# A change to a kernel

A Trainium2 kernel in raw Bass. Each change is traced through the code before it is run; then its result is given, and at the end why.

## The inputs

From the reference program:

~~~python
kernel_name = 'mk_conv_seq_d1_conv_nchw256_r4_248427'
_drawn_inputs = setup_inputs
def setup_inputs(seed: int=0):
    np.random.seed(seed)
    _w = jnp.asarray
    def _rec_inputs():
        import jax
        import jax.numpy as jnp
        _gk = jax.random.key(seed)
        x = 7.22e-05 + 1 * jax.random.normal(jax.random.fold_in(_gk, 1), (8, 64, 16, 16), jnp.float32)
        return x
    x = _rec_inputs()
    def _L0_conv_setup():
        import jax, jax.numpy as jnp
        import numpy as np
        EPS = 1e-05
        GROUPS = 32
        def group_norm(x, w, b):
            B, C, H, W = x.shape
            g = GROUPS
            xr = x.reshape(B, g, C // g, H * W)
            mean = xr.mean(axis=(2, 3), keepdims=True)
            var = xr.var(axis=(2, 3), keepdims=True)
            h = ((xr - mean) / jnp.sqrt(var + EPS)).reshape(B, C, H, W)
            return h * w[None, :, None, None] + b[None, :, None, None]
        key = jax.random.key(seed)
        ks = jax.random.split(key, 7)
        B, C, H, W = (8, 64, 16, 16)
        d = C // 8
        x = jax.random.normal(ks[0], (B, C, H, W), dtype=jnp.float32)
        norm_w = 1.0 + 0.1 * jax.random.normal(ks[1], (C,), dtype=jnp.float32)
        norm_b = 0.1 * jax.random.normal(ks[2], (C,), dtype=jnp.float32)
        s = 1.0 / np.sqrt(C)
        Wq = jax.random.normal(ks[3], (d, C), dtype=jnp.float32) * s
        Wk = jax.random.normal(ks[4], (d, C), dtype=jnp.float32) * s
        Wv = jax.random.normal(ks[5], (C, C), dtype=jnp.float32) * s
        Wproj = jax.random.normal(ks[6], (C, C), dtype=jnp.float32) * s
        gamma = jnp.full((1,), 0.5, dtype=jnp.float32)
        return {'x': x, 'norm_w': norm_w, 'norm_b': norm_b, 'Wq': Wq, 'Wk': Wk, 'Wv': Wv, 'Wproj': Wproj, 'gamma': gamma}
    _L0_conv_all = _L0_conv_setup()
    _L0_conv_in = {k: v for k, v in _L0_conv_all.items() if k in ('norm_w', 'norm_b', 'Wq', 'Wk', 'Wv', 'Wproj', 'gamma')}
    del _L0_conv_all
    return {'x': x, 'L0_conv_norm_w': _L0_conv_in['norm_w'], 'L0_conv_norm_b': _L0_conv_in['norm_b'], 'L0_conv_Wq': _L0_conv_in['Wq'], 'L0_conv_Wk': _L0_conv_in['Wk'], 'L0_conv_Wv': _L0_conv_in['Wv'], 'L0_conv_Wproj': _L0_conv_in['Wproj'], 'L0_conv_gamma': _L0_conv_in['gamma']}
def setup_inputs(seed=0):
    import zlib
    import numpy as np
    out = dict(_drawn_inputs(seed))
    spreads = {}
    factors = {'L0_conv_norm_w': 2.878}
    for name, (base, spread) in spreads.items():
        noise = np.random.default_rng([zlib.crc32(name.encode()), seed]).standard_normal(out[name].shape)
        drawn = base * np.exp(spread * noise) if base else spread * noise
        out[name] = jnp.asarray(drawn.astype(out[name].dtype))
    for name, factor in factors.items():
        out[name] = (out[name] * factor).astype(out[name].dtype)
    return out
~~~

## The kernel

This version passes the check below.

~~~python
from contextlib import ExitStack
import concourse.bass as bass
from concourse import mybir
ALU = mybir.AluOpType
ACT = mybir.ActivationFunctionType
AX_X = mybir.AxisListType.X
F32 = mybir.dt.float32
F32R = mybir.dt.float32r
BF16 = mybir.dt.bfloat16
B, C, HH, WW = 8, 64, 16, 16
N = HH * WW
GROUPS = 32
CPG = C // GROUPS
D = C // 8
EPS = 1e-5
SCALE = float(D) ** -0.5
P = 128
PAIRS = B // 2
QUADS = B // 4
PARTS = 4
ROWS = PARTS * D
NH = N // P
NORM_W, NORM_B, GAMMA, QMASK, KMASK = range(5)
WQ = KMASK + 1
WK = WQ + 2 * ROWS
WV = WK + 2 * ROWS
WPROJ = WV + P
PACK_COLS = WPROJ + P
WARM = (3968, 640, 1536, 512, 1024)
def build_attention(nc, x, pack, out):
    x_pairs = x.rearrange("(j s) c n -> j (s c) n", s=2)
    out_pairs = out.rearrange("(j s) c n -> j (s c) n", s=2)
    with ExitStack() as ctx:
        def sb(name, shape, dt=F32):
            return ctx.enter_context(nc.sbuf_tensor(name, shape, dt))
        def bank(name):
            return ctx.enter_context(nc.psum_tensor(name, [P, 512], F32))
        def sem(name):
            return ctx.enter_context(nc.semaphore(name))
        X = sb("X", [P, PAIRS, N])
        par = sb("par", [P, PACK_COLS])
        zeros = sb("zeros", [P, 512], BF16)
        neg_half_g = sb("neg_half_g", [P, P])
        ident = sb("ident", [P, P])
        exponent = sb("exponent", [P, 2])
        warm_exp = sb("warm_exp", [P, 1])
        stats = sb("stats", [P, PAIRS, 6])
        mv = sb("mv", [P, PAIRS, 2])
        dev = sb("dev", [P, PAIRS])
        dev2 = sb("dev2", [P, PAIRS])
        var = sb("var", [P, PAIRS])
        negm_w = sb("negm_w", [P, PAIRS])
        rstd = sb("rstd", [P, PAIRS])
        mul = sb("mul", [P, PAIRS])
        add = sb("add", [P, PAIRS])
        H = sb("H", [P, PAIRS, N])
        WU = sb("WU", [P, P])
        QKhi = sb("QKhi", [P, QUADS, 2 * N], F32R)
        Qs = sb("Qs", [P, QUADS, N], F32R)
        Ks = sb("Ks", [P, QUADS, N], F32R)
        WQS = sb("WQS", [P, 2 * ROWS])
        U = sb("U", [P, PAIRS, NH, P])
        negmax = sb("negmax", [P, B, NH])
        den = sb("den", [P, B, NH])
        rec = sb("rec", [P, B, NH])
        E = sb("E", [P, B, NH, N])
        A = sb("A", [P, B, NH, N])
        AT = sb("AT", [P, B, NH, N])
        Y = sb("Y", [P, PAIRS, N])
        bank_t = [bank("t0"), bank("t1")]
        bank_q, bank_k = bank_t
        bank_s = [bank(f"s{i}") for i in range(4)]
        bank_u = bank("bank_u")
        bank_o = bank("bank_o")
        bank_gn = [bank_s[3], bank_s[2]]
        bank_m = bank_o
        last = PAIRS - 1
        outputs = [(p, slice(0, N), (bank_o, bank_u)[p % 2]) for p in range(last)]
        outputs += [(last, slice(0, P), bank_u), (last, slice(P, N), bank_o)]
        x_in = [sem(f"x_in{j}") for j in range(PAIRS)]
        par_in = sem("par_in")
        zeros_set, neg_g_set, ident_set = sem("zeros_set"), sem("neg_g_set"), sem("ident_set")
        exponent_set, wq_scaled, pool_chain = sem("exponent_set"), sem("wq_scaled"), sem("pool_chain")
        stats_done, mv_done, group_stats = sem("stats_done"), sem("mv_done"), sem("group_stats")
        dev_done, dev2_done, var_done, negm_w_done = sem("dev_done"), sem("dev2_done"), sem("var_done"), sem("negm_w_done")
        rstd_done, mul_done, add_done = sem("rstd_done"), sem("mul_done"), sem("add_done")
        h_dve, h_act = sem("h_dve"), sem("h_act")
        wu_ready, wu_kept = sem("wu_ready"), sem("wu_kept")
        qk_ready, qk_high, qk_stacked = sem("qk_ready"), sem("qk_high"), sem("qk_stacked")
        u_ready, u_kept = sem("u_ready"), sem("u_kept")
        s_ready, max_done, exp_done = sem("s_ready"), sem("max_done"), sem("exp_done")
        rec_done, normed = sem("rec_done"), sem("normed")
        turned, at_even, at_odd = sem("turned"), sem("at_even"), sem("at_odd")
        pv_ready = sem("pv_ready")
        y_done, y_out = sem("y_done"), sem("y_out")
        block = ctx.enter_context(nc.Block())
        @block.sync
        def _(sp):
            for j in (0, 2):
                sp.dma_start(X[:, j, :], x_pairs[j]).then_inc(x_in[j], 16)
            for j in range(last):
                sp.wait_ge(y_done, j + 1)
                sp.dma_start(out_pairs[j], Y[:, j, :]).then_inc(y_out, 16)
            for h in range(NH):
                tokens = slice(h * P, (h + 1) * P)
                sp.wait_ge(y_done, PAIRS + h)
                sp.dma_start(out_pairs[last][:, tokens], Y[:, last, tokens]).then_inc(y_out, 16)
            sp.wait_ge(y_out, 16 * (last + NH))
        @block.gpsimd
        def _(pool):
            nc.gpsimd.memset(ident[:], 0.0).then_inc(pool_chain, 1)
            nc.gpsimd.memset(neg_half_g[:], -1.0 / CPG).then_inc(pool_chain, 1)
            pool.wait_ge(pool_chain, 1)
            nc.gpsimd.affine_select(out=ident[:], in_=ident[:], compare_op=ALU.not_equal, fill=1.0, base=0,
                                    pattern=[[-1, P]], channel_multiplier=1).then_inc(ident_set, 1)
            blocks = neg_half_g[:].rearrange("p (g c) -> p g c", c=CPG)
            pool.wait_ge(pool_chain, 2)
            nc.gpsimd.affine_select(out=blocks, in_=blocks, compare_op=ALU.is_ge, fill=0.0, base=0,
                                    pattern=[[-CPG, P // CPG], [0, CPG]], channel_multiplier=1).then_inc(pool_chain, 1)
            pool.wait_ge(pool_chain, 3)
            nc.gpsimd.affine_select(out=blocks, in_=blocks, compare_op=ALU.is_ge, fill=0.0, base=CPG - 1,
                                    pattern=[[CPG, P // CPG], [0, CPG]], channel_multiplier=-1).then_inc(neg_g_set, 1)
            nc.gpsimd.memset(exponent[:], -0.5).then_inc(exponent_set, 1)
            pool.wait_ge(par_in, 16)
            nc.gpsimd.tensor_scalar(WQS[:], par[:, WQ:WQ + 2 * ROWS], SCALE, None, ALU.mult).then_inc(wq_scaled, 1)
            pool.wait_ge(exponent_set, 1)
            for q in range(QUADS):
                two = slice(2 * q, 2 * q + 2)
                pool.wait_ge(var_done, q + 1)
                nc.gpsimd.tensor_tensor(rstd[:, two], var[:, two], exponent[:], ALU.pow).then_inc(rstd_done, 1)
        @block.scalar
        def _(act):
            for j in (1, 3):
                act.dma_start(X[:, j, :], x_pairs[j]).then_inc(x_in[j], 16)
            act.dma_start(par[:], pack).then_inc(par_in, 16)
            act.wait_ge(zeros_set, 1)
            nc.scalar.activation(warm_exp[:], zeros[:, 0:1], ACT.Exp)
            def keep_high(q, t):
                act.wait_ge(qk_ready, 2 * q + t + 1)
                nc.scalar.copy(QKhi[:, q, t * N:(t + 1) * N], (bank_q, bank_k)[t][:, 0:N]).then_inc(qk_high, 1)
            def norm_odd(q):
                j = 2 * q + 1
                act.wait_ge(mul_done, q + 1)
                act.wait_ge(add_done, 2 * q + 1)
                act.wait_ge(x_in[j], 16)
                nc.scalar.activation(H[:, j, :], X[:, j, :], ACT.Identity, bias=add[:, j:j + 1],
                                     scale=mul[:, j:j + 1]).then_inc(h_act, 1)
            def keep_u(q):
                act.wait_ge(u_ready, q + 1)
                nc.scalar.copy(U[:, 2 * q:2 * q + 2, :, :].rearrange("p j h c -> p (j h c)"), bank_u[:]).then_inc(u_kept, 1)
            def exps(b):
                act.wait_ge(max_done, b + 1)
                for h in range(NH):
                    nc.scalar.activation(E[:, b, h, :], bank_s[b % 4][:, h * N:(h + 1) * N], ACT.Exp,
                                         bias=negmax[:, b, h:h + 1], accum_out=den[:, b, h:h + 1]).then_inc(exp_done, 1)
            def keep_turned(b):
                act.wait_ge(turned, b + 1)
                nc.scalar.copy(AT[:, b, :, :].rearrange("p m n -> p (m n)"),
                               bank_t[b % 2][:]).then_inc((at_even, at_odd)[b % 2], 1)
            def keep_wu():
                act.wait_ge(wu_ready, 1)
                nc.scalar.activation(WU[:], bank_m[:, 0:P], ACT.Copy,
                                     scale=par[:, GAMMA:GAMMA + 1]).then_inc(wu_kept, 1)
            norm_odd(0)
            keep_wu()
            norm_odd(1)
            keep_high(0, 0)
            keep_high(0, 1)
            keep_u(0)
            keep_high(1, 0)
            exps(0)
            keep_high(1, 1)
            exps(1)
            keep_u(1)
            for b in range(2, B):
                exps(b)
                keep_turned(b - 2)
            keep_turned(B - 2)
        @block.vector
        def _(dve):
            nc.vector.memset(zeros[:], 0.0).then_inc(zeros_set, 1)
            def channel_stats(q):
                for j in (2 * q, 2 * q + 1):
                    dve.wait_ge(x_in[j], 16)
                    nc.vector.bn_stats(stats[:, j, :], X[:, j, :]).then_inc(stats_done, 1)
                for j in (2 * q, 2 * q + 1):
                    dve.wait_ge(stats_done, j + 1)
                    nc.vector.bn_aggr(mv[:, j, :], stats[:, j, :]).then_inc(mv_done, 1)
            def group_var(q):
                two = slice(2 * q, 2 * q + 2)
                dve.wait_ge(group_stats, q + 1)
                neg = bank_gn[q][:, 0:4].rearrange("p (j t) -> p t j", t=2)
                nc.vector.tensor_tensor(dev[:, two], neg[:, 0, :], mv[:, two, 0], ALU.add).then_inc(dev_done, 1)
                dve.wait_ge(dev_done, q + 1)
                nc.vector.tensor_tensor(dev2[:, two], dev[:, two], dev[:, two], ALU.mult).then_inc(dev2_done, 1)
                dve.wait_ge(dev2_done, q + 1)
                nc.vector.scalar_tensor_tensor(out=var[:, two], in0=dev2[:, two], scalar=EPS, in1=neg[:, 1, :],
                                               op0=ALU.add, op1=ALU.subtract).then_inc(var_done, 1)
                if q == 0:
                    dve.wait_ge(par_in, 16)
                nc.vector.tensor_scalar(negm_w[:, two], neg[:, 0, :], par[:, NORM_W:NORM_W + 1], None,
                                        ALU.mult).then_inc(negm_w_done, 1)
            def affine(q):
                j = 2 * q
                dve.wait_ge(rstd_done, q + 1)
                nc.vector.tensor_scalar(mul[:, j:j + 2], rstd[:, j:j + 2], par[:, NORM_W:NORM_W + 1], None,
                                        ALU.mult).then_inc(mul_done, 1)
                dve.wait_ge(negm_w_done, q + 1)
                for i in (1, 0):
                    nc.vector.tensor_scalar(add[:, j + i:j + i + 1], negm_w[:, j + i:j + i + 1],
                                            rstd[:, j + i:j + i + 1], par[:, NORM_B:NORM_B + 1], ALU.mult,
                                            ALU.add).then_inc(add_done, 1)
                dve.wait_ge(mul_done, q + 1)
                dve.wait_ge(add_done, 2 * q + 2)
                nc.vector.tensor_scalar(H[:, j, :], X[:, j, :], mul[:, j:j + 1], add[:, j:j + 1], ALU.mult,
                                        ALU.add).then_inc(h_dve, 1)
            def stack(q):
                for t, (dst, src, mask) in enumerate(((Qs, bank_q, QMASK), (Ks, bank_k, KMASK))):
                    dve.wait_ge(qk_high, 2 * q + t + 1)
                    nc.vector.scalar_tensor_tensor(out=dst[:, q, :], in0=QKhi[:, q, t * N:(t + 1) * N].bitcast(F32),
                                                   scalar=par[:, mask:mask + 1], in1=src[:, 0:N],
                                                   op0=ALU.mult, op1=ALU.add).then_inc(qk_stacked, 1)
            def row_max(b):
                dve.wait_ge(s_ready, b + 1)
                nc.vector.tensor_reduce(negmax[:, b, :], bank_s[b % 4][:].rearrange("p (h m) -> p h m", h=NH),
                                        AX_X, ALU.max, negate=True).then_inc(max_done, 1)
            def reciprocal(b):
                dve.wait_ge(exp_done, NH * (b + 1))
                nc.vector.reciprocal(rec[:, b, :], den[:, b, :]).then_inc(rec_done, 1)
            def normalize(b):
                dve.wait_ge(rec_done, b + 1)
                for h in range(NH):
                    nc.vector.tensor_scalar(A[:, b, h, :], E[:, b, h, :], rec[:, b, h:h + 1], None,
                                            ALU.mult).then_inc(normed, 1)
            def keep_turned(b):
                dve.wait_ge(turned, b + 1)
                nc.vector.tensor_copy(AT[:, b, :, :].rearrange("p m n -> p (m n)"), bank_t[b % 2][:]).then_inc(at_odd, 1)
            def residual(n):
                p, tokens, bank = outputs[n]
                dve.wait_ge(pv_ready, n + 1)
                nc.vector.tensor_tensor(Y[:, p, tokens], bank[:, tokens], X[:, p, tokens],
                                        ALU.add).then_inc(y_done, 1)
            channel_stats(0)
            channel_stats(1)
            group_var(0)
            group_var(1)
            affine(0)
            affine(1)
            stack(0)
            row_max(0)
            row_max(1)
            stack(1)
            for b in range(B):
                reciprocal(b)
                if b + 2 < B:
                    row_max(b + 2)
                normalize(b)
                if b % 2 == 1 and b >= 5:
                    residual(b // 2 - 2)
            residual(last - 1)
            keep_turned(B - 1)
            for h in range(NH):
                residual(last + h)
        @block.tensor
        def _(pe):
            pe.wait_ge(zeros_set, 1)
            def keep_warm(stage, bank):
                left = WARM[stage]
                while left > 0:
                    n = min(left, 512)
                    nc.tensor.matmul(bank[:, 0:n], zeros[:, 0:P], zeros[:, 0:n], start=True, stop=True)
                    left -= n
            def weights_u():
                pe.wait_ge(par_in, 16)
                nc.tensor.matmul(bank_m[:, 0:P], par[:, WV:WV + P], par[:, WPROJ:WPROJ + P], start=True,
                                 stop=True).then_inc(wu_ready, 1)
            def group_stats_of(q):
                if q == 0:
                    pe.wait_ge(neg_g_set, 1)
                pe.wait_ge(mv_done, 2 * q + 2)
                nc.tensor.matmul(bank_gn[q][:, 0:4], neg_half_g[:],
                                 mv[:, 2 * q:2 * q + 2, :].rearrange("p j t -> p (j t)"), start=True,
                                 stop=True).then_inc(group_stats, 1)
            def project_qk(q):
                if q == 0:
                    pe.wait_ge(wq_scaled, 1)
                pe.wait_ge(h_dve, q + 1)
                pe.wait_ge(h_act, q + 1)
                if q >= 1:
                    pe.wait_ge(qk_stacked, 2 * q)
                for dst, w in ((bank_q, WQS[:]), (bank_k, par[:, WK:WK + 2 * ROWS])):
                    for i, j in enumerate((2 * q, 2 * q + 1)):
                        mm = nc.tensor.matmul(dst[2 * ROWS * i:2 * ROWS * (i + 1), 0:N], w, H[:, j, :], start=True, stop=True)
                    mm.then_inc(qk_ready, 1)
            def project_u(q):
                if q == 0:
                    pe.wait_ge(wu_kept, 1)
                else:
                    pe.wait_ge(u_kept, q)
                for i, j in enumerate((2 * q, 2 * q + 1)):
                    for h in range(NH):
                        k = (i * NH + h) * P
                        mm = nc.tensor.matmul(bank_u[:, k:k + P], H[:, j, h * P:(h + 1) * P], WU[:], start=True,
                                              stop=True)
                mm.then_inc(u_ready, 1)
            def scores_by_query(p):
                if p % 2 == 0:
                    pe.wait_ge(qk_stacked, p + 2)
                for b in (2 * p, 2 * p + 1):
                    if p >= 2:
                        pe.wait_ge(exp_done, NH * (b - 3))
                    r = ROWS * (b % 4)
                    for h in range(NH):
                        mm = nc.tensor.matmul(bank_s[b % 4][:, h * N:(h + 1) * N],
                                              Qs[r:r + ROWS, b // 4, h * P:(h + 1) * P], Ks[r:r + ROWS, b // 4, :],
                                              start=True, stop=True)
                    mm.then_inc(s_ready, 1)
            def turn_attention(b):
                if b == 0:
                    pe.wait_ge(ident_set, 1)
                    pe.wait_ge(qk_stacked, 2 * QUADS)
                if b >= 2:
                    pe.wait_ge((at_even, at_odd)[b % 2], b // 2)
                for h in range(NH):
                    pe.wait_ge(normed, NH * b + h + 1)
                    for m in range(NH):
                        mm = nc.tensor.transpose(bank_t[b % 2][:, m * N + h * P:m * N + (h + 1) * P],
                                                 A[:, b, h, m * P:(m + 1) * P], ident[:])
                mm.then_inc(turned, 1)
            def weigh_values(n):
                p, tokens, bank = outputs[n]
                pe.wait_ge(at_even, p + 1)
                pe.wait_ge(at_odd, p + 1)
                if p % 2 == 0:
                    pe.wait_ge(u_kept, p // 2 + 1)
                if n == 0:
                    pe.wait_ge(wu_kept, 1)
                if n == 1:
                    pe.wait_ge(u_kept, QUADS)
                if n >= 2:
                    pe.wait_ge(y_done, n - 1)
                for m in range(NH):
                    for i in range(2):
                        mm = nc.tensor.matmul(bank[i * C:(i + 1) * C, tokens], U[:, p, m, i * C:(i + 1) * C],
                                              AT[:, 2 * p + i, m, tokens], start=(m == 0), stop=(m == NH - 1))
                mm.then_inc(pv_ready, 1)
            keep_warm(0, bank_s[0])
            group_stats_of(0)
            keep_warm(1, bank_s[0])
            group_stats_of(1)
            keep_warm(2, bank_s[0])
            weights_u()
            project_qk(0)
            project_u(0)
            keep_warm(3, bank_s[0])
            scores_by_query(0)
            project_qk(1)
            project_u(1)
            scores_by_query(1)
            for p in range(PAIRS):
                if p + 2 < PAIRS:
                    scores_by_query(p + 2)
                turn_attention(2 * p)
                if p >= 1:
                    weigh_values(p - 1)
                turn_attention(2 * p + 1)
            for h in range(NH):
                weigh_values(last + h)
def pack_parameters(norm_w, norm_b, Wq, Wk, Wv, Wproj, gamma, np):
    pack = np.zeros((P, PACK_COLS), np.float32)
    part = (np.arange(P) % ROWS) // D
    pack[:, QMASK] = np.where(part >= 2, -1.0, 0.0)
    pack[:, KMASK] = np.where(part % 2 == 1, -1.0, 0.0)
    for s in range(2):
        rows = slice(s * C, (s + 1) * C)
        pack[rows, NORM_W], pack[rows, NORM_B] = norm_w, norm_b
        for part in range(PARTS):
            k = s * ROWS + part * D
            pack[rows, WQ + k:WQ + k + D] = Wq.T
            pack[rows, WK + k:WK + k + D] = Wk.T
        pack[rows, WV + s * C:WV + (s + 1) * C] = Wv
        pack[rows, WPROJ + s * C:WPROJ + (s + 1) * C] = Wproj.T
    pack[:, GAMMA] = gamma[0]
    return pack
def kernel(x, L0_conv_norm_w, L0_conv_norm_b, L0_conv_Wq, L0_conv_Wk, L0_conv_Wv, L0_conv_Wproj, L0_conv_gamma):
    import numpy as np
    import concourse.bacc as bacc
    from concourse.bass_utils import run_bass_kernel_spmd
    x = np.ascontiguousarray(x).reshape(B, C, N)
    pack = pack_parameters(*(np.asarray(v) for v in (L0_conv_norm_w, L0_conv_norm_b, L0_conv_Wq, L0_conv_Wk,
                                                      L0_conv_Wv, L0_conv_Wproj, L0_conv_gamma)), np)
    nc = bacc.Bacc("TRN2", target_bir_lowering=False, num_devices=1)
    arrays = {"x_dram": x, "pack_dram": pack}
    args = [nc.dram_tensor(name, v.shape, F32, kind="ExternalInput").ap() for name, v in arrays.items()]
    out = nc.dram_tensor("out_dram", (B, C, N), F32, kind="ExternalOutput").ap()
    build_attention(nc, *args, out)
    got = run_bass_kernel_spmd(nc, [arrays], core_ids=[0])
    return got.results[0]["out_dram"].reshape(B, C, HH, WW)
~~~

## The check

Each version is built for the chip and then run in the instruction-level simulator with its race detector on. The run must end, and the outputs must be finite and agree with the reference within bounds. A version can fail by a data race, a semaphore race, a deadlock, NaN or inf, wrong values, a read of memory that it has not written, or a refusal by the build. The simulator fills memory that was never written with NaN and refuses most reads of bytes that still belong to an earlier tile.

## Change 1, to the kernel above

~~~diff
--- before.py
+++ after.py
@@ -27,6 +27,7 @@
 WPROJ = WV + P
 PACK_COLS = WPROJ + P
 WARM = (3968, 640, 1536, 512, 1024)
+COPIED_BY_DVE = (2, 5, 7)
 def build_attention(nc, x, pack, out):
     x_pairs = x.rearrange("(j s) c n -> j (s c) n", s=2)
     out_pairs = out.rearrange("(j s) c n -> j (s c) n", s=2)
@@ -64,8 +65,8 @@
         den = sb("den", [P, B, NH])
         rec = sb("rec", [P, B, NH])
         E = sb("E", [P, B, NH, N])
-        A = sb("A", [P, B, NH, N])
-        AT = sb("AT", [P, B, NH, N])
+        ET = sb("ET", [P, B, NH, N])
+        O = sb("O", [P, PAIRS, N])
         Y = sb("Y", [P, PAIRS, N])
         bank_t = [bank("t0"), bank("t1")]
         bank_q, bank_k = bank_t
@@ -89,8 +90,8 @@
         qk_ready, qk_high, qk_stacked = sem("qk_ready"), sem("qk_high"), sem("qk_stacked")
         u_ready, u_kept = sem("u_ready"), sem("u_kept")
         s_ready, max_done, exp_done = sem("s_ready"), sem("max_done"), sem("exp_done")
-        rec_done, normed = sem("rec_done"), sem("normed")
-        turned, at_even, at_odd = sem("turned"), sem("at_even"), sem("at_odd")
+        rec_done, scaled = sem("rec_done"), sem("scaled")
+        turned, et_even, et_odd = sem("turned"), sem("et_even"), sem("et_odd")
         pv_ready = sem("pv_ready")
         y_done, y_out = sem("y_done"), sem("y_out")
         block = ctx.enter_context(nc.Block())
@@ -155,8 +156,8 @@
                                          bias=negmax[:, b, h:h + 1], accum_out=den[:, b, h:h + 1]).then_inc(exp_done, 1)
             def keep_turned(b):
                 act.wait_ge(turned, b + 1)
-                nc.scalar.copy(AT[:, b, :, :].rearrange("p m n -> p (m n)"),
-                               bank_t[b % 2][:]).then_inc((at_even, at_odd)[b % 2], 1)
+                nc.scalar.copy(ET[:, b, :, :].rearrange("p m n -> p (m n)"),
+                               bank_t[b % 2][:]).then_inc((et_even, et_odd)[b % 2], 1)
             def keep_wu():
                 act.wait_ge(wu_ready, 1)
                 nc.scalar.activation(WU[:], bank_m[:, 0:P], ACT.Copy,
@@ -172,10 +173,11 @@
             keep_high(1, 1)
             exps(1)
             keep_u(1)
-            for b in range(2, B):
-                exps(b)
-                keep_turned(b - 2)
-            keep_turned(B - 2)
+            for b in range(B):
+                if b >= 1 and b + 1 < B:
+                    exps(b + 1)
+                if b not in COPIED_BY_DVE:
+                    keep_turned(b)
         @block.vector
         def _(dve):
             nc.vector.memset(zeros[:], 0.0).then_inc(zeros_set, 1)
@@ -227,19 +229,18 @@
             def reciprocal(b):
                 dve.wait_ge(exp_done, NH * (b + 1))
                 nc.vector.reciprocal(rec[:, b, :], den[:, b, :]).then_inc(rec_done, 1)
-            def normalize(b):
-                dve.wait_ge(rec_done, b + 1)
-                for h in range(NH):
-                    nc.vector.tensor_scalar(A[:, b, h, :], E[:, b, h, :], rec[:, b, h:h + 1], None,
-                                            ALU.mult).then_inc(normed, 1)
             def keep_turned(b):
                 dve.wait_ge(turned, b + 1)
-                nc.vector.tensor_copy(AT[:, b, :, :].rearrange("p m n -> p (m n)"), bank_t[b % 2][:]).then_inc(at_odd, 1)
+                nc.vector.tensor_copy(ET[:, b, :, :].rearrange("p m n -> p (m n)"), bank_t[b % 2][:]).then_inc((et_even, et_odd)[b % 2], 1)
+            def scale_output(n):
+                p, tokens, bank = outputs[n]
+                dve.wait_ge(pv_ready, n + 1)
+                shares = bank[:, N + tokens.start:N + tokens.stop]
+                nc.vector.tensor_tensor(O[:, p, tokens], bank[:, tokens], shares, ALU.mult).then_inc(scaled, 1)
             def residual(n):
                 p, tokens, bank = outputs[n]
-                dve.wait_ge(pv_ready, n + 1)
-                nc.vector.tensor_tensor(Y[:, p, tokens], bank[:, tokens], X[:, p, tokens],
-                                        ALU.add).then_inc(y_done, 1)
+                dve.wait_ge(scaled, n + 1)
+                nc.vector.tensor_tensor(Y[:, p, tokens], O[:, p, tokens], X[:, p, tokens], ALU.add).then_inc(y_done, 1)
             channel_stats(0)
             channel_stats(1)
             group_var(0)
@@ -251,14 +252,18 @@
             row_max(1)
             stack(1)
             for b in range(B):
-                reciprocal(b)
                 if b + 2 < B:
                     row_max(b + 2)
-                normalize(b)
-                if b % 2 == 1 and b >= 5:
+                reciprocal(b)
+                if b in COPIED_BY_DVE:
+                    keep_turned(b)
+                if b % 2 == 1 and b >= 3:
+                    scale_output(b // 2 - 1)
+                if b % 2 == 0 and b >= 4:
                     residual(b // 2 - 2)
             residual(last - 1)
-            keep_turned(B - 1)
+            for h in range(NH):
+                scale_output(last + h)
             for h in range(NH):
                 residual(last + h)
         @block.tensor
@@ -320,17 +325,17 @@
                     pe.wait_ge(ident_set, 1)
                     pe.wait_ge(qk_stacked, 2 * QUADS)
                 if b >= 2:
-                    pe.wait_ge((at_even, at_odd)[b % 2], b // 2)
+                    pe.wait_ge((et_even, et_odd)[b % 2], b // 2)
                 for h in range(NH):
-                    pe.wait_ge(normed, NH * b + h + 1)
+                    pe.wait_ge(exp_done, NH * b + h + 1)
                     for m in range(NH):
                         mm = nc.tensor.transpose(bank_t[b % 2][:, m * N + h * P:m * N + (h + 1) * P],
-                                                 A[:, b, h, m * P:(m + 1) * P], ident[:])
+                                                 E[:, b, h, m * P:(m + 1) * P], ident[:])
                 mm.then_inc(turned, 1)
             def weigh_values(n):
                 p, tokens, bank = outputs[n]
-                pe.wait_ge(at_even, p + 1)
-                pe.wait_ge(at_odd, p + 1)
+                pe.wait_ge(et_even, p + 1)
+                pe.wait_ge(et_odd, p + 1)
                 if p % 2 == 0:
                     pe.wait_ge(u_kept, p // 2 + 1)
                 if n == 0:
@@ -338,11 +343,17 @@
                 if n == 1:
                     pe.wait_ge(u_kept, QUADS)
                 if n >= 2:
-                    pe.wait_ge(y_done, n - 1)
+                    pe.wait_ge(scaled, n - 1)
                 for m in range(NH):
                     for i in range(2):
                         mm = nc.tensor.matmul(bank[i * C:(i + 1) * C, tokens], U[:, p, m, i * C:(i + 1) * C],
-                                              AT[:, 2 * p + i, m, tokens], start=(m == 0), stop=(m == NH - 1))
+                                              ET[:, 2 * p + i, m, tokens], start=(m == 0), stop=(m == NH - 1))
+                pe.wait_ge(rec_done, 2 * p + 2)
+                for h in range(tokens.start // P, tokens.stop // P):
+                    for i in range(2):
+                        mm = nc.tensor.matmul(bank[i * C:(i + 1) * C, N + h * P:N + (h + 1) * P],
+                                              rec[:, 2 * p + i, h:h + 1].to_broadcast([P, C]), ident[:], start=True,
+                                              stop=True)
                 mm.then_inc(pv_ready, 1)
             keep_warm(0, bank_s[0])
             group_stats_of(0)
@@ -357,13 +368,14 @@
             project_qk(1)
             project_u(1)
             scores_by_query(1)
+            turn_attention(0)
             for p in range(PAIRS):
+                turn_attention(2 * p + 1)
                 if p + 2 < PAIRS:
                     scores_by_query(p + 2)
-                turn_attention(2 * p)
-                if p >= 1:
-                    weigh_values(p - 1)
-                turn_attention(2 * p + 1)
+                if p < last:
+                    turn_attention(2 * p + 2)
+                    weigh_values(p)
             for h in range(NH):
                 weigh_values(last + h)
 def pack_parameters(norm_w, norm_b, Wq, Wk, Wv, Wproj, gamma, np):
~~~

### Trace

1. Hunks, in order.
- `COPIED_BY_DVE = (2, 5, 7)` is new.
- SBUF: `A`, `AT` (each [P,8,2,256] F32) go; `ET` (same shape) and `O` [P,4,256] come.
- Semaphores: `normed`, `at_even`, `at_odd` go; `scaled`, `et_even`, `et_odd` come.
- ACT: `keep_turned` writes `ET`; the final loop skips b = 2, 5, 7.
- DVE: `normalize` goes; `keep_turned` writes `ET`; `scale_output` is new; `residual` reads `O`. The loop is reordered.
- PE: `turn_attention` transposes `E`, waiting on `exp_done`. `weigh_values` reads `ET`, waits on `rec_done`, and writes reciprocals into columns 256..511 of `bank_o`/`bank_u`. The tail order changes.

2. SBUF space: a [P,8,2,256] F32 tensor takes 16384 bytes per partition. `A` and `AT` free 32768; `ET` and `O` take 16384 + 4096 = 20480. Usage shrinks.

3. Algebra: E is transposed unnormalised, so the product must be multiplied per query token by 1/den. The new matmul has `rec[:, 2*p+i, h:h+1].to_broadcast([P, C])` stationary (K=128, M=64) and `ident` moving (N=128), giving out[c, n] = rec[n]. Rows i*64..i*64+63 at columns 256+h*128 hold sample 2p+i, half h. The product sits at columns `tokens`, so the column pairing is right. Residual X is added after the scaling, also right.

4. Does `start=True` on the share matmuls damage the finished product in that bank? The Trainium skill on PSUM says such a matmul clears only the bits over the bank and written quadrants; unwritten bytes keep their data. The product group has already issued m = 0 and m = 1 for both i, and PE matmuls complete in program order. Nothing accumulates there afterwards, so the product survives. The share for h=1 likewise leaves h=0's data.

5. PE order: turn 0; turn 1, scores p=2, turn 2, weigh 0; turn 3, scores p=3, turn 4, weigh 1; turn 5, turn 6, weigh 2; turn 7; weigh 3, 4. ACT: exps 0, exps 1, keep 0, exps 2, keep 1, exps 3, exps 4, keep 3, exps 5, keep 4, exps 6, exps 7, keep 6. DVE: max 2, rec 0; max 3, rec 1; max 4, rec 2, keep 2; max 5, rec 3, scale 0; max 6, rec 4, res 0; max 7, rec 5, keep 5, scale 1; rec 6, res 1; rec 7, keep 7, scale 2; res 2; scale 3, 4; res 3, 4.

6. Is there a cycle? First trip: turn 1 needs exps 1, scores b=4 needs `exp_done` 2, b=5 needs 4; all come before keep 0's successors. DVE max 4 then has `s_ready` 5. Turn 2 needs `exp_done` 6 and `et_even` 1, both from ACT; DVE keep 2 follows at `turned` 3. Weigh 0 needs `rec_done` 2, `et_even` 1, `et_odd` 1: met.
Middle: turn 3 needs exps 3 and keep 1; scores b=7 needs `exp_done` 8, which is exps 3. Turn 4 needs exps 4 and `et_even` 2, from DVE keep 2. Weigh 1 needs `et_odd` 2 (ACT keep 3) and `rec_done` 4, which precedes scale 0 on DVE. Turn 5 needs exps 5 and `et_odd` 2; then DVE keep 5 and scale 1 run.
Last: weigh 2 needs `scaled` 1, `et_odd` 3, `rec_done` 6. Turn 7 needs exps 7. Weigh 3 needs `scaled` 2, `et_even` 4 from ACT keep 6, `et_odd` 4 from keep 7; weigh 4 needs `scaled` 3. Scale 3 and 4 are after both. No cycle appears.

7. `et_even` is incremented by ACT (0, 4, 6) and DVE (2). Could b=4 stand in for b=2 at value 2? Copy 4 needs turn 4, and turn 4 already waits on `et_even` 2. Copy 6 is bound likewise by `et_even` 3. `et_odd` gets ACT 1, 3 then DVE 5, 7; turn 5 waits on `et_odd` 2 before copy 5 exists. Each threshold has one meaning.

8. Removing `normalize` drops `rec_done` and `normed` waits. The new reader of `rec` is PE, guarded by `pe.wait_ge(rec_done, 2 * p + 2)`. The readers of E are guarded by `exp_done` per half. Bank reuse: weigh 2 rewrites `bank_o` only after `scaled` 1, weigh 3 rewrites `bank_u` after `scaled` 2, and weigh 4 rewrites `bank_o` after `scaled` 3. `residual` no longer touches PSUM, and its `O` read is guarded by `scaled` n+1. Ordering is sound.

9. Operand legality of `scale_output`:
`shares = bank[:, N + tokens.start:N + tokens.stop]`
`nc.vector.tensor_tensor(O[:, p, tokens], bank[:, tokens], shares, ALU.mult)`
`outputs` gives `bank` as `bank_o` or `bank_u`, both from `nc.psum_tensor`. So in0 and in1 are both PSUM tensors, [128,256] or [128,128], neither a [P,1] pointer scalar. Is that allowed? The Trainium skill on PSUM states that a VectorE instruction may take at most one tensor input from PSUM, and that given two the chip reads the second as zeros without an error. The exceptions (pointer scalars, the match pairs) do not apply to `tensor_tensor`.

10. Do the older instructions break the same rule? `dev` adds `neg` (PSUM) to `mv` (SBUF); `var` uses `dev2` (SBUF) with `neg`; `stack` uses `QKhi` (SBUF) with one bank; the old `residual` used one bank with `X`. Each takes a single PSUM tensor. The new instruction is the first with two, and all five `scale_output` calls have it.

11. Consequence: a build that enforces the operand rule refuses the kernel before anything runs. If nothing checked it and the chip's behaviour were reproduced, `O` would be the product times 0 and Y would be X, without the attention term at gamma 0.5: wrong values. The skill does not say which tool checks this rule, so the second possibility remains.

12. Weighing: synchronisation, bank reuse, accumulation bits and algebra close. The one fault is the pair of PSUM inputs in `scale_output`, present on every schedule. The build comes before execution, so refusal is the likeliest first failure, with wrong values as the fallback.

Verdict before the run: the build refuses it (chance of passing: 6 in 100).

### Result

The version was refused by the build.

~~~text
AssertionError: tensor_tensor: in0 and in1 cannot both be in PSUM; an instruction reads at most one non-scalar input from PSUM (copy one to SBUF first)
  line 408, in kernel: build_attention(nc, *args, out)
  line 181, in build_attention: @block.vector
  line 261, in _: scale_output(b // 2 - 1)
  line 239, in scale_output: nc.vector.tensor_tensor(O[:, p, tokens], bank[:, tokens], shares, ALU.mult).then_inc(scaled, 1)
~~~

## Trying a fix

Step 9 found this fault: line 239 in `scale_output`, first reached from line 261, gives `tensor_tensor` `bank[:, tokens]` as in0 and `shares` as in1, both in PSUM. One must reach SBUF first; copying `shares` inside `scale_output` mends all five calls.

~~~diff
--- before.py
+++ after.py
@@ -68,4 +68,5 @@
         ET = sb("ET", [P, B, NH, N])
         O = sb("O", [P, PAIRS, N])
+        R = sb("R", [P, PAIRS, N])
         Y = sb("Y", [P, PAIRS, N])
         bank_t = [bank("t0"), bank("t1")]
@@ -92,4 +93,5 @@
         s_ready, max_done, exp_done = sem("s_ready"), sem("max_done"), sem("exp_done")
         rec_done, scaled = sem("rec_done"), sem("scaled")
+        shares_kept = sem("shares_kept")
         turned, et_even, et_odd = sem("turned"), sem("et_even"), sem("et_odd")
         pv_ready = sem("pv_ready")
@@ -237,5 +239,7 @@
                 dve.wait_ge(pv_ready, n + 1)
                 shares = bank[:, N + tokens.start:N + tokens.stop]
-                nc.vector.tensor_tensor(O[:, p, tokens], bank[:, tokens], shares, ALU.mult).then_inc(scaled, 1)
+                nc.vector.tensor_copy(R[:, p, tokens], shares).then_inc(shares_kept, 1)
+                dve.wait_ge(shares_kept, n + 1)
+                nc.vector.tensor_tensor(O[:, p, tokens], bank[:, tokens], R[:, p, tokens], ALU.mult).then_inc(scaled, 1)
             def residual(n):
                 p, tokens, bank = outputs[n]
~~~

The multiply now has one PSUM input, and its wait on `shares_kept` n + 1 orders the copy before it. `scaled` therefore still releases the bank after both reads. `R` takes 4096 bytes per partition, less than the 12288 that the change freed. The tensor block comes after the refused line, so its `to_broadcast` stationary operand may hide a second refusal; the waits show no cycle, so passing is likely. Chance of passing: 87 in 100.

The patched version passed the check.

The run confirms that the patch builds, including the `to_broadcast` operand that the forecast doubted, and ends with outputs within bounds; the patched version was not run on a chip. It cures the fault: one PSUM input remains in each `scale_output` call. It gives DVE one more instruction and a wait on it per call. ACT could copy the shares instead: ACT would wait on `pv_ready` before the copy, `scale_output` would wait for the copy, and the copy's place in ACT's queue would need its own deadlock trace. That form was not run.

## Why change 1 failed

The deciding rule is on the Trainium skill's PSUM page: a VectorE instruction takes at most one tensor input from PSUM, pointer scalars and the match pairs apart. Two slices of one bank count as two inputs.

Before the change the rule was kept because `normalize` scaled `E` by `rec` in SBUF before the product, so `residual` had one bank to read and paired it with `X` in SBUF.

On a chip. The build refuses this version, so no program exists and nothing reaches a chip.

The trace in hindsight. The verdict before the run was right, and step 9 decided it. Step 10's comparison holds: `dev`, `var`, `stack` and the old `residual` each take one PSUM tensor.

Steps 11 and 12 chose refusal over wrong values without a printed line naming a tool that checks the rule; the assertion settles that doubt. The refused version could not test the conclusions on deadlock, accumulation bits and bank reuse. The patched version keeps the change's queue orders, adding only the copy and its wait on DVE, and its pass supports them.

To carry over. When a change gives a VectorE instruction two tensor inputs, check the memory of both: at most one may be in PSUM, even when both are slices of one bank. Pointer scalars do not count, and the match pairs are exempt.
